# A change to a kernel

A Trainium2 kernel in raw Bass. Each change is traced through the code before it is run; then its result is given, and at the end why.

## The inputs

From the reference program:

~~~python
kernel_name = 'mk_conv_preact_d1_conv_nchw256_e9570a'
_drawn_inputs = setup_inputs
def setup_inputs(seed: int = 0):
    np.random.seed(seed)
    _w = jnp.asarray
    def _rec_inputs():
        import jax
        import jax.numpy as jnp
        _gk = jax.random.key(seed)
        x = -7.109e-05 + 0.9999 * jax.random.normal(jax.random.fold_in(_gk, 1), (16, 256, 128, 128), jnp.float32)
        return x
    x = _rec_inputs()
    def _L0_conv_setup():
        import jax, jax.numpy as jnp
        import numpy as np
        POS_IDX = np.array([0, 2, 4, 10, 14, 20, 22, 24])
        NEG_IDX = np.array([6, 7, 8, 11, 13, 16, 17, 18])
        def _build_rpdc_kernel(weight):
            C = weight.shape[0]
            w = weight.reshape(C, 1, 9)
            tap = w[:, :, 1:]
            buf = jnp.zeros((C, 1, 25), dtype=weight.dtype)
            buf = buf.at[:, :, POS_IDX].set(tap)
            buf = buf.at[:, :, NEG_IDX].set(-tap)
            return buf.reshape(C, 1, 5, 5)
        key = jax.random.key(seed)
        kx, kw = jax.random.split(key)
        x = jax.random.normal(kx, (16, 256, 128, 128), dtype=jnp.float32)
        weight = jax.random.normal(kw, (256, 1, 3, 3), dtype=jnp.float32) * 0.1
        return {'x': x, 'weight': weight}
    _L0_conv_all = _L0_conv_setup()
    _L0_conv_in = {k: v for k, v in _L0_conv_all.items() if k in ('weight', )}
    del _L0_conv_all
    return {
        "x": x,
        "L0_conv_weight": _L0_conv_in["weight"],
    }
def setup_inputs(seed=0):
    import zlib
    import numpy as np
    out = dict(_drawn_inputs(seed))
    spreads = {}
    factors = {}
    for name, (base, spread) in spreads.items():
        noise = np.random.default_rng([zlib.crc32(name.encode()), seed]).standard_normal(out[name].shape)
        drawn = base * np.exp(spread * noise) if base else spread * noise
        out[name] = jnp.asarray(drawn.astype(out[name].dtype))
    for name, factor in factors.items():
        out[name] = (out[name] * factor).astype(out[name].dtype)
    return out
~~~

## The kernel

This version passes the check below.

~~~python
from contextlib import ExitStack
import numpy as np
import concourse.bass as bass
from concourse import mybir
F32 = mybir.dt.float32
F32R = mybir.dt.float32r
ALU = mybir.AluOpType
ACT = mybir.ActivationFunctionType
P = 128
BLK = 32
QR = P // BLK
HALO = 2
OUTW = BLK - 2 * HALO
TAPS = 8
PERIOD = 5
DH = 5
DIAGS = DH + QR - 1
CG = 8
QB = 4
SLOTS = 4
PAIRS = CG // 2
RING = 4
AHEAD = 3
STAGGERED = PAIRS - 1
SLOT_BUFFER = [0, 1, 0, 2]
REUSE = [2, PAIRS, 2, PAIRS]
BANKS = 2
EPS = 1e-5
POS = [0, 2, 4, 10, 14, 20, 22, 24]
NEG = [6, 7, 8, 11, 13, 16, 17, 18]
SCALE_STEPS = ["inverse", "square", "ratio", "scale"]
def after(t, step):
    return t * len(SCALE_STEPS) + (SCALE_STEPS.index(step) + 1)
def preact_conv(nc, x, taps, tap_select, band_mask, out):
    B, C, H, W = x.shape
    G = C // CG
    assert H == P and B // QB == SLOTS
    NBLK = -(-W // OUTW)
    WP = NBLK * OUTW
    GAP = WP - W
    ROWS = QB * NBLK
    IS = BLK + 2
    HALF = ROWS // 2 * BLK
    REPS = -(-OUTW // PERIOD)
    NJ = DH * PERIOD
    N_ALL = CG * H * W
    x_q = x.rearrange("(k b) (g c) (i q) w -> g k b q i c w", b=QB, c=CG, q=QR)
    out_q = out.rearrange("(k b) (g c) (i q) w -> g k b q i c w", b=QB, c=CG, q=QR)
    with ExitStack() as ctx:
        def sb(name, shape, dt=F32):
            return ctx.enter_context(nc.sbuf_tensor(name, shape, dt))
        def sem(name):
            return ctx.enter_context(nc.semaphore(name))
        SLOT = CG * QB * WP + 2 * HALO
        xt = sb("xt", [P, SLOTS, SLOT])
        patches = sb("patches", [P, max(SLOT_BUFFER) + 1, 2 * ROWS, IS])
        hi = sb("hi", [P, RING, 2 * ROWS, IS], F32R)
        lo = sb("lo", [P, RING, 2 * ROWS, IS], F32R)
        z = sb("z", [P, 2, QB, CG // 2 * NBLK, BLK])
        bands = sb("bands", [P, CG, 2, 3 * QR, BLK], F32R)
        periods = sb("periods", [P, C, NJ])
        per_hi = sb("per_hi", [P, CG, DIAGS * PERIOD], F32R)
        per_lo = sb("per_lo", [P, CG, DIAGS * PERIOD], F32R)
        mask = sb("mask", [P, REPS * PERIOD])
        ones = sb("ones", [P, P])
        eps = sb("eps", [P, 1])
        sum_x = sb("sum_x", [P, 2, QB])
        sum_d2 = sb("sum_d2", [P, 2, QB])
        mean = sb("mean", [P, SLOTS, QB])
        var = sb("var", [P, QB])
        root = sb("root", [P, QB])
        inverse = sb("inverse", [P, QB])
        square = sb("square", [P, QB])
        ratio = sb("ratio", [P, QB])
        spare = sb("spare", [P, 1])
        scale = sb("scale", [P, SLOTS, QB])
        scratch = xt[0:TAPS, SLOTS - 2:SLOTS].rearrange("p k n -> p (k n)")
        select_t = scratch[:, 0:NJ * P].rearrange("t (j k) -> t j k", j=NJ)
        taps_t = scratch[:, NJ * P:NJ * P + C]
        conv = ctx.enter_context(nc.psum_tensor("conv", [P, BANKS, 2, 512], F32))
        mean_ps = ctx.enter_context(nc.psum_tensor("mean_ps", [P, 512], F32))
        var_ps = ctx.enter_context(nc.psum_tensor("var_ps", [P, 512], F32))
        unused = ctx.enter_context(nc.psum_tensor("unused", [P, CG, W], F32))
        loaded = [sem(f"loaded{k}") for k in range(SLOTS)]
        stored = sem("stored")
        consts_in = sem("consts_in")
        ones_set = sem("ones_set")
        zeros_set = sem("zeros_set")
        period_made = sem("period_made")
        period_kept = sem("period_kept")
        per_hi_made = sem("per_hi_made")
        per_lo_made = sem("per_lo_made")
        band_made = sem("band_made")
        sum_made = sem("sum_made")
        d2_made = sem("d2_made")
        mean_summed = sem("mean_summed")
        d2_summed = sem("d2_summed")
        mean_made = sem("mean_made")
        root_made = sem("root_made")
        scale_step = sem("scale_step")
        border_set = sem("border_set")
        patches_made = sem("patches_made")
        ends_set = sem("ends_set")
        hi_made = sem("hi_made")
        lo_made = sem("lo_made")
        conv_made = sem("conv_made")
        bank_free = sem("bank_free")
        added = sem("added")
        def x_cols(k, first, n):
            at = xt[:, k, HALO + first:HALO + first + 1]
            return bass.AP(tensor=at.tensor, offset=at.offset, ap=[at.ap[0], [CG * WP, QB], [WP, CG], [1, n]])
        def slot_image(k, b):
            return x_cols(k, 0, W)[:, b]
        def bands_of(c, part):
            e = 0 if c // 2 == STAGGERED else QR - HALO
            return bands[:, c, part, e:e + DIAGS, 0:REPS * PERIOD].rearrange("p e (a r) -> p e a r", r=PERIOD)
        def repeated(v):
            return v.rearrange("p (e r) -> p e r", r=PERIOD).unsqueeze(2).broadcast_to([P, DIAGS, REPS, PERIOD])
        def mask_of():
            return mask[:, :].rearrange("p (a r) -> p a r", r=PERIOD).unsqueeze(1)\
                .broadcast_to([P, DIAGS, REPS, PERIOD])
        def per_parts():
            for q in range(QR):
                for channels, e in ((slice(0, 2 * STAGGERED), q), (slice(2 * STAGGERED, CG), (q + HALO) % QR)):
                    yield slice(q * BLK, (q + 1) * BLK), channels, slice(e * PERIOD, e * PERIOD + NJ)
        PER_PARTS = 2 * QR
        periods_g = periods[:, :, :].rearrange("p (g c) j -> p g c j", c=CG)
        block = ctx.enter_context(nc.Block())
        @block.sync
        def _(sp):
            def load(g, k):
                for b in range(QB):
                    for q in range(QR):
                        sp.dma_start(slot_image(k, b)[q * BLK:(q + 1) * BLK], x_q[g, k, b, q])\
                            .then_inc(loaded[k], 16)
            def store(g, k):
                t = g * SLOTS + k
                for b in range(QB):
                    sp.wait_ge(added, (t * 2 + 1) * QB + b + 1)
                    for q in range(QR):
                        sp.dma_start(out_q[g, k, b, q], slot_image(k, b)[q * BLK:(q + 1) * BLK])\
                            .then_inc(stored, 16)
                sp.wait_ge(stored, (t * 16 + 16) * QB * QR)
            sp.dma_start(select_t, tap_select).then_inc(consts_in, 16)
            sp.dma_start(taps_t, taps).then_inc(consts_in, 16)
            sp.dma_start(mask[:, :], band_mask).then_inc(consts_in, 16)
            for k in range(SLOTS):
                if k == SLOTS - 2:
                    sp.wait_ge(period_made, NJ)
                load(0, k)
            with sp.Fori(0, G - 1) as g:
                for k in range(SLOTS):
                    store(g, k)
                    load(g + 1, k)
            for k in range(SLOTS):
                store(G - 1, k)
        @block.tensor
        def _(pe):
            pe.wait_ge(consts_in, 48)
            for j in range(NJ):
                if j >= 2 * BANKS:
                    pe.wait_ge(period_kept, j - 2 * BANKS + 1)
                nc.tensor.matmul(conv[:, j // 2 % BANKS, j % 2, 0:C], select_t[:, j, :], taps_t,
                                 start=True, stop=True).then_inc(period_made, 1)
            pe.wait_ge(ones_set, 2)
            def mean_sum(t, k):
                pe.wait_ge(sum_made, t * QB + QB)
                nc.tensor.matmul(mean_ps[:, 0:QB], ones[:, :], sum_x[:, k % 2, :], start=True, stop=True)\
                    .then_inc(mean_summed, 1)
            def d2_sum(t, k):
                pe.wait_ge(d2_made, t * QB + QB)
                nc.tensor.matmul(var_ps[:, 0:QB], ones[:, :], sum_d2[:, k % 2, :], start=True, stop=True)\
                    .then_inc(d2_summed, 1)
            def quads(g, first, last):
                for k in range(SLOTS):
                    t = g * SLOTS + k
                    for c in range(CG):
                        if k == 0:
                            pe.wait_ge(band_made, (g * CG + c + 1) * 2)
                        if c % 2 == 0:
                            pe.wait_ge(lo_made, t * PAIRS + c // 2 + 1)
                        pe.wait_ge(bank_free, t * CG + c + 1)
                        if c // 2 == STAGGERED:
                            windows = [(0, 1), (QR, 0)]
                        else:
                            windows = [(0, 2), (QR, 1), (2 * QR, 0)]
                        products = [(*window, *parts) for window in windows
                                    for parts in ((0, hi), (0, lo), (1, hi))]
                        for n, (e, place, part, moving) in enumerate(products):
                            pair = moving[:, (k * PAIRS + c // 2) % RING].rearrange("p (b n) i -> p b n i", b=QB)
                            for half in range(2):
                                mm = nc.tensor.matmul(
                                    conv[:, c % BANKS, half, 0:HALF],
                                    bands[:, c, part, e:e + QR, :],
                                    pair[:, half * (QB // 2):(half + 1) * (QB // 2),
                                         c % 2 * NBLK:(c % 2 + 1) * NBLK, place:place + BLK],
                                    start=(n == 0), stop=(n == len(products) - 1))
                        mm.then_inc(conv_made, 1)
                        if c == 0:
                            d2_sum(t, k)
                        if c == 0 and not (last and k + 1 >= SLOTS):
                            mean_sum(t + 1, k + 1)
            mean_sum(0, 0)
            quads(0, True, False)
            with pe.Fori(1, G - 1) as g:
                quads(g, False, False)
            quads(G - 1, False, True)
        @block.scalar
        def _(act):
            def sums(t, g, k, images):
                act.wait_ge(loaded[k % SLOTS], (g * 16 + 16) * QB * QR)
                for b in images:
                    if b > 0:
                        act.wait_ge(sum_made, t * QB + b)
                    elif not isinstance(t, int) or t > 0:
                        act.wait_ge(d2_made, t * QB)
                    nc.scalar.activation(unused[:, :, :], slot_image(k % SLOTS, b), ACT.Identity,
                                         accum_out=sum_x[:, k % 2, b:b + 1]).then_inc(sum_made, 1)
            def make_mean(t, k):
                act.wait_ge(mean_summed, t + 1)
                nc.scalar.activation(mean[:, k % SLOTS, :], mean_ps[:, 0:QB], ACT.Identity, scale=1.0 / N_ALL)\
                    .then_inc(mean_made, 1)
            def set_border(t, k):
                act.wait_ge(mean_made, t + 1)
                m = mean[:, k % SLOTS, :].unsqueeze(2).unsqueeze(3)
                nc.scalar.activation(x_cols(k % SLOTS, W, GAP), m.broadcast_to([P, QB, CG, GAP]), ACT.Identity)\
                    .then_inc(border_set, 1)
                act.wait_ge(border_set, t * 2 + 1)
                nc.scalar.activation(x_cols(k % SLOTS, -HALO, HALO)[:, :, 0:1], m.broadcast_to([P, QB, 1, HALO]),
                                     ACT.Identity).then_inc(border_set, 1)
            def squares(t, k, images):
                act.wait_ge(mean_made, t + 1)
                for b in images:
                    if b > 0:
                        act.wait_ge(d2_made, t * QB + b)
                    nc.scalar.activation(unused[:, :, :], slot_image(k % SLOTS, b), ACT.Square,
                                         bias=mean[:, k % SLOTS, b:b + 1], scale=-1.0,
                                         accum_out=sum_d2[:, k % 2, b:b + 1]).then_inc(d2_made, 1)
            def take_root(t, first):
                act.wait_ge(d2_summed, t + 1)
                if not first:
                    act.wait_ge(scale_step, after(t - 1, "scale"))
                nc.scalar.activation(var[:, :], var_ps[:, 0:QB], ACT.Identity, bias=eps[:, :], scale=1.0 / N_ALL)\
                    .then_inc(root_made, 1)
                nc.scalar.activation(root[:, :], var_ps[:, 0:QB], ACT.Sqrt, bias=eps[:, :], scale=1.0 / N_ALL)\
                    .then_inc(root_made, 1)
            def ends(n, p, k, quad):
                if not isinstance(n, int) or n >= REUSE[p]:
                    act.wait_ge(lo_made, n - REUSE[p] + 1)
                act.wait_ge(mean_made, quad + 1)
                m = mean[:, k % SLOTS, :].unsqueeze(2).unsqueeze(3).broadcast_to([P, QB, 2 * NBLK, 2])
                v = patches[:, SLOT_BUFFER[p]].rearrange("p (b n) i -> p b n i", b=QB)
                if p != STAGGERED:
                    nc.scalar.activation(v[:, :, :, 0:IS:IS - 1], m, ACT.Identity).then_inc(ends_set, 1)
                else:
                    for part, place in ((slice(0, HALO * BLK), BLK), (slice(HALO * BLK, P), 0)):
                        nc.scalar.activation(v[part, :, :, place:place + 1], m[part, :, :, 0:1], ACT.Identity)\
                            .then_inc(ends_set, 1)
            def split_hi(n, slot, quad):
                p = slot % PAIRS
                if p in (0, 1, STAGGERED):
                    ends(n, p, slot // PAIRS, quad)
                    act.wait_ge(ends_set, quad * 4 + p + 1)
                act.wait_ge(patches_made, n + 1)
                if not isinstance(n, int) or n >= RING:
                    act.wait_ge(bank_free, (n - RING) * 2 + 2 + BANKS)
                used = BLK + 1 if p == STAGGERED else IS
                nc.scalar.activation(hi[:, slot % RING, :, 0:used], patches[:, SLOT_BUFFER[p], :, 0:used],
                                     ACT.Identity).then_inc(hi_made, 1)
            def round_periods(g):
                if not isinstance(g, int) or g >= 1:
                    act.wait_ge(band_made, g * CG * 2)
                    act.wait_ge(per_lo_made, g * PER_PARTS)
                for part, channels, at in per_parts():
                    nc.scalar.activation(per_hi[part, channels, at], periods_g[part, g, channels],
                                         ACT.Identity).then_inc(per_hi_made, 1)
            def quads(g, first, last):
                nc.scalar.activation(spare[:, :], ones[:, 0:1], ACT.Sqrt)
                for k in range(SLOTS):
                    t = g * SLOTS + k
                    ahead = not (last and k + 1 >= SLOTS)
                    for p in range(PAIRS):
                        if not (last and k * PAIRS + p + AHEAD >= SLOTS * PAIRS):
                            split_hi(t * PAIRS + p + AHEAD, k * PAIRS + p + AHEAD, t + (p + AHEAD) // PAIRS)
                        half = range(p % 2 * (QB // 2), (p % 2 + 1) * (QB // 2))
                        if p == 0:
                            take_root(t, first and k == 0)
                        if p == 0 and ahead:
                            make_mean(t + 1, k + 1)
                            set_border(t + 1, k + 1)
                        if p < 2 and ahead:
                            squares(t + 1, k + 1, half)
                        if p >= 2 and not (last and k + 2 >= SLOTS):
                            sums(t + 2, g + (k + 2) // SLOTS, k + 2, half)
                    if k == SLOTS - 2 and not last:
                        round_periods(g + 1)
            act.wait_ge(zeros_set, SLOTS + 3)
            act.wait_ge(period_kept, NJ)
            round_periods(0)
            sums(0, 0, 0, range(QB))
            make_mean(0, 0)
            set_border(0, 0)
            squares(0, 0, range(QB))
            for n in range(AHEAD):
                split_hi(n, n, 0)
            sums(1, 0, 1, range(QB))
            quads(0, True, False)
            with act.Fori(1, G - 1) as g:
                quads(g, False, False)
            quads(G - 1, False, True)
        @block.gpsimd
        def _(pool):
            for k in range(SLOTS - 2):
                nc.gpsimd.memset(xt[:, k, CG * QB * WP:], 0.0).then_inc(zeros_set, 1)
            nc.gpsimd.memset(per_hi[:, :, :].bitcast(F32), 0.0).then_inc(zeros_set, 1)
            nc.gpsimd.memset(per_lo[:, :, :].bitcast(F32), 0.0).then_inc(zeros_set, 1)
            def rest_of_periods(g):
                if not isinstance(g, int) or g >= 1:
                    pool.wait_ge(band_made, g * CG * 2)
                    pool.wait_ge(lo_made, (g * SLOTS - 1) * PAIRS + AHEAD)
                for n, (part, channels, at) in enumerate(per_parts()):
                    if n > 0:
                        pool.wait_ge(per_lo_made, g * PER_PARTS + n)
                    pool.wait_ge(per_hi_made, g * PER_PARTS + n + 1)
                    nc.gpsimd.tensor_tensor(per_lo[part, channels, at], periods_g[part, g, channels],
                                            per_hi[part, channels, at].bitcast(F32), ALU.subtract)\
                        .then_inc(per_lo_made, 1)
            def make_bands(g, p):
                pool.wait_ge(per_lo_made, (g + 1) * PER_PARTS)
                for c in (2 * p, 2 * p + 1):
                    for part, per in enumerate((per_hi, per_lo)):
                        nc.gpsimd.tensor_tensor(bands_of(c, part), mask_of(), repeated(per[:, c, :].bitcast(F32)),
                                                ALU.mult).then_inc(band_made, 1)
            def rest(n, slot):
                p = slot % PAIRS
                pool.wait_ge(hi_made, n + 1)
                used = BLK + 1 if p == STAGGERED else IS
                nc.gpsimd.tensor_tensor(lo[:, slot % RING, :, 0:used], patches[:, SLOT_BUFFER[p], :, 0:used],
                                        hi[:, slot % RING, :, 0:used].bitcast(F32), ALU.subtract)\
                    .then_inc(lo_made, 1)
            def quads(g, first, last):
                for k in range(SLOTS):
                    t = g * SLOTS + k
                    if k == SLOTS - 1 and not last:
                        rest_of_periods(g + 1)
                        pool.wait_ge(per_lo_made, (g + 2) * PER_PARTS)
                    for p in range(PAIRS):
                        n, slot = t * PAIRS + p + AHEAD, k * PAIRS + p + AHEAD
                        if not (last and slot >= SLOTS * PAIRS):
                            rest(n, slot)
                        if k == SLOTS - 1 and not last and p >= 2:
                            pool.wait_ge(conv_made, t * CG + 2 * (p - 1))
                            make_bands(g + 1, p - 2)
                        if k == 0 and p < 2 and not first:
                            pool.wait_ge(conv_made, t * CG)
                            make_bands(g, p + 2)
            pool.wait_ge(consts_in, 48)
            pool.wait_ge(period_made, NJ)
            for k in range(SLOTS - 2, SLOTS):
                nc.gpsimd.memset(xt[:, k, CG * QB * WP:], 0.0).then_inc(zeros_set, 1)
            pool.wait_ge(zeros_set, SLOTS + 3)
            rest_of_periods(0)
            for p in range(PAIRS):
                make_bands(0, p)
            for n in range(AHEAD):
                rest(n, n)
            quads(0, True, False)
            with pool.Fori(1, G - 1) as g:
                quads(g, False, False)
            quads(G - 1, False, True)
        @block.vector
        def _(dve):
            SECOND_ADDS = {1: [0], 2: [1], 3: [2, 3]}
            FIRST_ADDS = {5: [0, 1, 2], 7: [3]}
            def scale_of(t, k, step):
                if step == "inverse":
                    dve.wait_ge(root_made, t * 2 + 2)
                    nc.vector.reciprocal(inverse[:, :], root[:, :]).then_inc(scale_step, 1)
                if step == "square":
                    dve.wait_ge(scale_step, after(t, "inverse"))
                    nc.vector.scalar_tensor_tensor(out=square[:, :], in0=inverse[:, :], scalar=-0.5, in1=inverse[:, :],
                                                   op0=ALU.mult, op1=ALU.mult).then_inc(scale_step, 1)
                if step == "ratio":
                    dve.wait_ge(scale_step, after(t, "square"))
                    nc.vector.tensor_tensor(ratio[:, :], square[:, :], var[:, :], ALU.mult).then_inc(scale_step, 1)
                if step == "scale":
                    dve.wait_ge(scale_step, after(t, "ratio"))
                    nc.vector.scalar_tensor_tensor(out=scale[:, k % SLOTS, :], in0=ratio[:, :], scalar=1.5,
                                                   in1=inverse[:, :], op0=ALU.add, op1=ALU.mult)\
                        .then_inc(scale_step, 1)
            def to_patches(n, slot, quad):
                k, c = slot // PAIRS % SLOTS, slot % PAIRS * 2
                p = slot % PAIRS
                if not isinstance(n, int) or n >= REUSE[p]:
                    dve.wait_ge(lo_made, n - REUSE[p] + 1)
                dve.wait_ge(border_set, quad * 2 + 2)
                first = xt[:, k, c * WP:c * WP + 1]
                src = bass.AP(tensor=first.tensor, offset=first.offset,
                              ap=[first.ap[0], [CG * WP, QB], [OUTW, 2 * NBLK], [1, BLK]])
                v = patches[:, SLOT_BUFFER[p]]
                if p != STAGGERED:
                    nc.vector.transpose(v[:, :, 1:1 + BLK], src).then_inc(patches_made, 1)
                else:
                    nc.vector.transpose(v[0:HALO * BLK, :, 0:BLK], src[0:HALO * BLK])
                    nc.vector.transpose(v[HALO * BLK:P, :, 1:1 + BLK], src[HALO * BLK:P]).then_inc(patches_made, 1)
            def from_patches(t, k, c, first):
                dve.wait_ge(conv_made, t * CG + c + 1)
                if c == 0:
                    if not (first and k == 0):
                        dve.wait_ge(added, (t * 2 - 1) * QB)
                if c == CG // 2:
                    if not (first and k == 0):
                        dve.wait_ge(added, t * 2 * QB)
                at = c % (CG // 2) * NBLK
                dst = z[:, c // (CG // 2), :, at:at + NBLK, :]
                nc.vector.transpose(dst, conv[:, c % BANKS, :, 0:HALF]).then_inc(bank_free, 1)
            def add(t, k, half, b):
                if half == 0 and b == 0:
                    dve.wait_ge(scale_step, after(t, "scale"))
                dve.wait_ge(bank_free, t * CG + (half + 1) * (CG // 2) + BANKS)
                at = (b * CG + half * (CG // 2)) * WP + HALO
                result = xt[:, k, at:at + CG // 2 * WP].rearrange("p (n w) -> p n w", w=OUTW)
                nc.vector.scalar_tensor_tensor(out=result, in0=z[:, half, b, :, 0:OUTW], scalar=scale[:, k, b:b + 1],
                                               in1=result, op0=ALU.mult, op1=ALU.add).then_inc(added, 1)
            def quads(g, first, last):
                for k in range(SLOTS):
                    t = g * SLOTS + k
                    for c in range(CG):
                        if c % 2 == 0 and not (last and k * PAIRS + c // 2 + AHEAD >= SLOTS * PAIRS):
                            to_patches(t * PAIRS + c // 2 + AHEAD, k * PAIRS + c // 2 + AHEAD,
                                       t + (c // 2 + AHEAD) // PAIRS)
                        from_patches(t, k, c, first)
                        if c == 3:
                            scale_of(t, k, "square")
                        for b in SECOND_ADDS.get(c, ()) if not (first and k == 0) else ():
                            add(t - 1, (k - 1) % SLOTS, 1, b)
                        for b in FIRST_ADDS.get(c, ()):
                            add(t, k, 0, b)
                        if c == 2:
                            scale_of(t, k, "inverse")
                        if c == 3:
                            scale_of(t, k, "ratio")
                        if c == 4:
                            scale_of(t, k, "scale")
                if last:
                    for b in range(QB):
                        add(t, k, 1, b)
            nc.vector.memset(bands[:, :, :, :, :].bitcast(F32), 0.0).then_inc(zeros_set, 1)
            nc.vector.memset(ones[:, :], 1.0).then_inc(ones_set, 1)
            nc.vector.memset(eps[:, :], EPS).then_inc(ones_set, 1)
            dve.wait_ge(consts_in, 48)
            for j in range(NJ):
                dve.wait_ge(period_made, j + 1)
                nc.vector.tensor_copy(periods[:, :, j], conv[:, j // 2 % BANKS, j % 2, 0:C]).then_inc(period_kept, 1)
            for n in range(AHEAD):
                to_patches(n, n, 0)
            dve.sem_inc(bank_free, BANKS)
            quads(0, True, False)
            with dve.Fori(1, G - 1) as g:
                quads(g, False, False)
            quads(G - 1, False, True)
def tap_selection():
    s = np.zeros((TAPS, DH, PERIOD, QR, BLK), np.float32)
    for d in range(DH):
        for r in range(PERIOD):
            for wi in range(BLK):
                at = 5 * (DH - 1 - d) + (wi - r) % PERIOD
                if at in POS:
                    s[POS.index(at), d, r, :, wi] = 1.0
                if at in NEG:
                    s[NEG.index(at), d, r, :, wi] = -1.0
    return s.reshape(TAPS, DH * PERIOD, P)
def band_positions():
    m = np.zeros((QR, BLK, -(-OUTW // PERIOD) * PERIOD), np.float32)
    for wi in range(BLK):
        m[:, wi, max(0, wi - 2 * HALO):min(OUTW, wi + 1)] = 1.0
    return m.reshape(P, -1)
def kernel(x, L0_conv_weight):
    import numpy as _np
    import concourse.bacc as _bacc
    from concourse import mybir as _mybir
    from concourse.bass_utils import run_bass_kernel_spmd as _run
    nc = _bacc.Bacc("TRN2", target_bir_lowering=False, num_devices=1)
    arrays = {
        "x_dram": _np.ascontiguousarray(x),
        "taps_dram": _np.ascontiguousarray(_np.asarray(L0_conv_weight).reshape(-1, TAPS + 1)[:, 1:].T),
        "tap_select_dram": tap_selection(),
        "band_mask_dram": band_positions(),
    }
    args = [nc.dram_tensor(n, a.shape, _mybir.dt.from_np(a.dtype), kind="ExternalInput").ap()
            for n, a in arrays.items()]
    out = nc.dram_tensor("out_dram", arrays["x_dram"].shape, _mybir.dt.float32, kind="ExternalOutput").ap()
    preact_conv(nc, *args, out)
    r = _run(nc, [arrays], core_ids=[0])
    return r.results[0]["out_dram"]
~~~

## The check

Each version is built for the chip and then run in the instruction-level simulator with its race detector on. The run must end, and the outputs must be finite and agree with the reference within bounds. A version can fail by a data race, a semaphore race, a deadlock, NaN or inf, wrong values, a read of memory that it has not written, or a refusal by the build. The simulator fills memory that was never written with NaN and refuses most reads of bytes that still belong to an earlier tile.

## Change 1, to the kernel above

~~~diff
--- before.py
+++ after.py
@@ -21,7 +21,7 @@
 PAIRS = CG // 2
 RING = 4
 AHEAD = 3
-STAGGERED = PAIRS - 1
+STAGGERED = CG - 1
 SLOT_BUFFER = [0, 1, 0, 2]
 REUSE = [2, PAIRS, 2, PAIRS]
 BANKS = 2
@@ -112,7 +112,7 @@
         def slot_image(k, b):
             return x_cols(k, 0, W)[:, b]
         def bands_of(c, part):
-            e = 0 if c // 2 == STAGGERED else QR - HALO
+            e = 0 if c == STAGGERED else QR - HALO
             return bands[:, c, part, e:e + DIAGS, 0:REPS * PERIOD].rearrange("p e (a r) -> p e a r", r=PERIOD)
         def repeated(v):
             return v.rearrange("p (e r) -> p e r", r=PERIOD).unsqueeze(2).broadcast_to([P, DIAGS, REPS, PERIOD])
@@ -121,7 +121,7 @@
                 .broadcast_to([P, DIAGS, REPS, PERIOD])
         def per_parts():
             for q in range(QR):
-                for channels, e in ((slice(0, 2 * STAGGERED), q), (slice(2 * STAGGERED, CG), (q + HALO) % QR)):
+                for channels, e in ((slice(0, STAGGERED), q), (slice(STAGGERED, CG), (q + HALO) % QR)):
                     yield slice(q * BLK, (q + 1) * BLK), channels, slice(e * PERIOD, e * PERIOD + NJ)
         PER_PARTS = 2 * QR
         periods_g = periods[:, :, :].rearrange("p (g c) j -> p g c j", c=CG)
@@ -180,7 +180,7 @@
                         if c % 2 == 0:
                             pe.wait_ge(lo_made, t * PAIRS + c // 2 + 1)
                         pe.wait_ge(bank_free, t * CG + c + 1)
-                        if c // 2 == STAGGERED:
+                        if c == STAGGERED:
                             windows = [(0, 1), (QR, 0)]
                         else:
                             windows = [(0, 2), (QR, 1), (2 * QR, 0)]
@@ -248,25 +248,28 @@
                 if not isinstance(n, int) or n >= REUSE[p]:
                     act.wait_ge(lo_made, n - REUSE[p] + 1)
                 act.wait_ge(mean_made, quad + 1)
-                m = mean[:, k % SLOTS, :].unsqueeze(2).unsqueeze(3).broadcast_to([P, QB, 2 * NBLK, 2])
+                m = mean[:, k % SLOTS, :].unsqueeze(2).unsqueeze(3)
                 v = patches[:, SLOT_BUFFER[p]].rearrange("p (b n) i -> p b n i", b=QB)
-                if p != STAGGERED:
-                    nc.scalar.activation(v[:, :, :, 0:IS:IS - 1], m, ACT.Identity).then_inc(ends_set, 1)
-                else:
-                    for part, place in ((slice(0, HALO * BLK), BLK), (slice(HALO * BLK, P), 0)):
-                        nc.scalar.activation(v[part, :, :, place:place + 1], m[part, :, :, 0:1], ACT.Identity)\
-                            .then_inc(ends_set, 1)
+                if p != STAGGERED // 2:
+                    nc.scalar.activation(v[:, :, :, 0:IS:IS - 1], m.broadcast_to([P, QB, 2 * NBLK, 2]),
+                                         ACT.Identity).then_inc(ends_set, 1)
+                    return
+                nc.scalar.activation(v[:, :, 0:NBLK, 0:IS:IS - 1], m.broadcast_to([P, QB, NBLK, 2]), ACT.Identity)\
+                    .then_inc(ends_set, 1)
+                for part, places in ((slice(0, HALO * BLK), slice(BLK, IS)), (slice(HALO * BLK, P), slice(0, 1))):
+                    nc.scalar.activation(v[part, :, NBLK:, places],
+                                         m.broadcast_to([P, QB, NBLK, places.stop - places.start])[part],
+                                         ACT.Identity).then_inc(ends_set, 1)
             def split_hi(n, slot, quad):
                 p = slot % PAIRS
-                if p in (0, 1, STAGGERED):
+                if p != 2:
                     ends(n, p, slot // PAIRS, quad)
-                    act.wait_ge(ends_set, quad * 4 + p + 1)
+                    act.wait_ge(ends_set, quad * 5 + (5 if p == 3 else p + 1))
                 act.wait_ge(patches_made, n + 1)
                 if not isinstance(n, int) or n >= RING:
                     act.wait_ge(bank_free, (n - RING) * 2 + 2 + BANKS)
-                used = BLK + 1 if p == STAGGERED else IS
-                nc.scalar.activation(hi[:, slot % RING, :, 0:used], patches[:, SLOT_BUFFER[p], :, 0:used],
-                                     ACT.Identity).then_inc(hi_made, 1)
+                nc.scalar.activation(hi[:, slot % RING], patches[:, SLOT_BUFFER[p]], ACT.Identity)\
+                    .then_inc(hi_made, 1)
             def round_periods(g):
                 if not isinstance(g, int) or g >= 1:
                     act.wait_ge(band_made, g * CG * 2)
@@ -291,17 +294,19 @@
                         if p < 2 and ahead:
                             squares(t + 1, k + 1, half)
                         if p >= 2 and not (last and k + 2 >= SLOTS):
-                            sums(t + 2, g + (k + 2) // SLOTS, k + 2, half)
+                            sums(t + 2, g + (k + 2) // SLOTS, k + 2, range(QB - 1) if p == 2 else range(QB - 1, QB))
                     if k == SLOTS - 2 and not last:
                         round_periods(g + 1)
+            sums(0, 0, 0, range(QB))
             act.wait_ge(zeros_set, SLOTS + 3)
             act.wait_ge(period_kept, NJ)
             round_periods(0)
-            sums(0, 0, 0, range(QB))
+            act.wait_ge(ones_set, 2)
             make_mean(0, 0)
             set_border(0, 0)
+            split_hi(0, 0, 0)
             squares(0, 0, range(QB))
-            for n in range(AHEAD):
+            for n in range(1, AHEAD):
                 split_hi(n, n, 0)
             sums(1, 0, 1, range(QB))
             quads(0, True, False)
@@ -310,6 +315,7 @@
             quads(G - 1, False, True)
         @block.gpsimd
         def _(pool):
+            nc.gpsimd.memset(bands[:, :, :, :, :].bitcast(F32), 0.0).then_inc(zeros_set, 1)
             for k in range(SLOTS - 2):
                 nc.gpsimd.memset(xt[:, k, CG * QB * WP:], 0.0).then_inc(zeros_set, 1)
             nc.gpsimd.memset(per_hi[:, :, :].bitcast(F32), 0.0).then_inc(zeros_set, 1)
@@ -334,10 +340,8 @@
             def rest(n, slot):
                 p = slot % PAIRS
                 pool.wait_ge(hi_made, n + 1)
-                used = BLK + 1 if p == STAGGERED else IS
-                nc.gpsimd.tensor_tensor(lo[:, slot % RING, :, 0:used], patches[:, SLOT_BUFFER[p], :, 0:used],
-                                        hi[:, slot % RING, :, 0:used].bitcast(F32), ALU.subtract)\
-                    .then_inc(lo_made, 1)
+                nc.gpsimd.tensor_tensor(lo[:, slot % RING], patches[:, SLOT_BUFFER[p]],
+                                        hi[:, slot % RING].bitcast(F32), ALU.subtract).then_inc(lo_made, 1)
             def quads(g, first, last):
                 for k in range(SLOTS):
                     t = g * SLOTS + k
@@ -360,16 +364,20 @@
                 nc.gpsimd.memset(xt[:, k, CG * QB * WP:], 0.0).then_inc(zeros_set, 1)
             pool.wait_ge(zeros_set, SLOTS + 3)
             rest_of_periods(0)
-            for p in range(PAIRS):
-                make_bands(0, p)
-            for n in range(AHEAD):
-                rest(n, n)
+            make_bands(0, 0)
+            rest(0, 0)
+            make_bands(0, 1)
+            rest(1, 1)
+            make_bands(0, 2)
+            rest(2, 2)
+            make_bands(0, 3)
             quads(0, True, False)
             with pool.Fori(1, G - 1) as g:
                 quads(g, False, False)
             quads(G - 1, False, True)
         @block.vector
         def _(dve):
+            BEFORE_FROM = (2, 4)
             SECOND_ADDS = {1: [0], 2: [1], 3: [2, 3]}
             FIRST_ADDS = {5: [0, 1, 2], 7: [3]}
             def scale_of(t, k, step):
@@ -394,15 +402,19 @@
                 if not isinstance(n, int) or n >= REUSE[p]:
                     dve.wait_ge(lo_made, n - REUSE[p] + 1)
                 dve.wait_ge(border_set, quad * 2 + 2)
-                first = xt[:, k, c * WP:c * WP + 1]
-                src = bass.AP(tensor=first.tensor, offset=first.offset,
-                              ap=[first.ap[0], [CG * WP, QB], [OUTW, 2 * NBLK], [1, BLK]])
-                v = patches[:, SLOT_BUFFER[p]]
-                if p != STAGGERED:
-                    nc.vector.transpose(v[:, :, 1:1 + BLK], src).then_inc(patches_made, 1)
+                v = patches[:, SLOT_BUFFER[p]].rearrange("p (b n) i -> p b n i", b=QB)
+                def channels(c, count):
+                    first = xt[:, k, c * WP:c * WP + 1]
+                    return bass.AP(tensor=first.tensor, offset=first.offset,
+                                   ap=[first.ap[0], [CG * WP, QB], [OUTW, count * NBLK], [1, BLK]])
+                if p != STAGGERED // 2:
+                    nc.vector.transpose(v[:, :, :, 1:1 + BLK], channels(c, 2)).then_inc(patches_made, 1)
                 else:
-                    nc.vector.transpose(v[0:HALO * BLK, :, 0:BLK], src[0:HALO * BLK])
-                    nc.vector.transpose(v[HALO * BLK:P, :, 1:1 + BLK], src[HALO * BLK:P]).then_inc(patches_made, 1)
+                    nc.vector.transpose(v[:, :, 0:NBLK, 1:1 + BLK], channels(c, 1))
+                    rows01, rows23 = slice(0, HALO * BLK), slice(HALO * BLK, P)
+                    nc.vector.transpose(v[rows01, :, NBLK:, 0:BLK], channels(c + 1, 1)[rows01])
+                    nc.vector.transpose(v[rows23, :, NBLK:, 1:1 + BLK], channels(c + 1, 1)[rows23])\
+                        .then_inc(patches_made, 1)
             def from_patches(t, k, c, first):
                 dve.wait_ge(conv_made, t * CG + c + 1)
                 if c == 0:
@@ -426,10 +438,13 @@
                 for k in range(SLOTS):
                     t = g * SLOTS + k
                     for c in range(CG):
+                        if c not in BEFORE_FROM:
+                            from_patches(t, k, c, first)
                         if c % 2 == 0 and not (last and k * PAIRS + c // 2 + AHEAD >= SLOTS * PAIRS):
                             to_patches(t * PAIRS + c // 2 + AHEAD, k * PAIRS + c // 2 + AHEAD,
                                        t + (c // 2 + AHEAD) // PAIRS)
-                        from_patches(t, k, c, first)
+                        if c in BEFORE_FROM:
+                            from_patches(t, k, c, first)
                         if c == 3:
                             scale_of(t, k, "square")
                         for b in SECOND_ADDS.get(c, ()) if not (first and k == 0) else ():
@@ -445,7 +460,6 @@
                 if last:
                     for b in range(QB):
                         add(t, k, 1, b)
-            nc.vector.memset(bands[:, :, :, :, :].bitcast(F32), 0.0).then_inc(zeros_set, 1)
             nc.vector.memset(ones[:, :], 1.0).then_inc(ones_set, 1)
             nc.vector.memset(eps[:, :], EPS).then_inc(ones_set, 1)
             dve.wait_ge(consts_in, 48)
~~~

### Trace

1. The hunks, in order.
   - `STAGGERED` goes from 3 (a pair index) to 7 (a channel).
   - `bands_of` tests `c`.
   - `per_parts` splits channels 0..6 and 7.
   - The PE's `windows` test is on `c`.
   - `ends` on ACT writes `patches` with 1, 1 and 3 increments of `ends_set` for p = 0, 1, 3.
   - `split_hi` waits `quad * 5 + ...` and copies the full width of 34 into `hi`.
   - `sums` for t+2 go three images at p = 2 and one at p = 3.
   - The ACT start: `sums(0, ...)` comes first, a wait on `ones_set` is added, and `split_hi(0, 0, 0)` precedes `squares`.
   - The `bands` memset moves from DVE to Pool.
   - `rest` on Pool takes the full width into `lo`.
   - The Pool start interleaves `make_bands` and `rest`.
   - `to_patches` on DVE uses three transposes for p = 3.
   - `from_patches` precedes `to_patches` except at c = 2 and 4.

2. Sizes: NBLK = 5, WP = 140, GAP = 12, IS = 34, ROWS = 20, DIAGS = 8. `patches` has three buffers, each 40 by 34 per partition.

3. Bands. Does channel 6 find all its diagonals? It now uses windows 0:4, 4:8 and 8:12. `bands_of(6, part)` fills positions 2:10. Positions 0, 1, 10 and 11 hold the zeros of `nc.gpsimd.memset(bands[...]...)`. Channel 7 uses e = 0 and fills 0:8, and windows (0, 1) and (4, 0) read 0:8. `per_parts` writes channels `slice(0, 7)` at e = q and channel 7 at (q + 2) % 4. It still yields 8 parts, which matches `PER_PARTS`. The arithmetic closes.

4. `zeros_set`. Pool now gives 1 for `bands`, 2 for `xt` tails, 2 for `per_hi` and `per_lo`, then 2 more tails, 7 in all. The former count was 6 from Pool and 1 from DVE. Both waits are `SLOTS + 3` = 7, so all memsets must have landed. Pool passes its own wait before `make_bands`, so the zeros are ordered before the multiplied bands. The PE's `band_made` wait follows. No early meeting of the wait is possible.

5. The ACT start. Does `sums(0, ...)` before the `zeros_set` wait read a tail being memset? `slot_image(0, b)` ends at 2 + 31*140 + 128 = 4470, and the tail starts at 4480, so they are disjoint. `set_border` does touch 4480..4481, but it follows the `zeros_set` wait of 7. `eps` and `ones` are covered by `act.wait_ge(ones_set, 2)`.

6. Start-up cycle check.
   - `split_hi(0)` needs `patches_made` 1, from `to_patches(0)` after `border_set` 2, which is already issued.
   - `to_patches(2)` needs `lo_made` 1, from `rest(0, 0)`, which needs `hi_made` 1 and `make_bands(0, 0)`.
   - `make_bands(0, 0)` needs `per_lo_made` 8, from `rest_of_periods(0)`.
   - `rest(1, 1)` needs `split_hi(1)`, which ACT reaches after `squares`, and those wait only on `mean_made` and their own `d2_made`.
   
   No cycle.

7. DVE order in the steady state. At c = 0, `from_patches` waits `conv_made` t*8+1. The PE's channel 0 needs `lo_made` t*4+1, whose patch was moved earlier (three ahead), and `bank_free` t*8+1, met by the two seeded counts. Then `to_patches(t*4+3)` follows. At c = 6 the PE needs `bank_free` t*8+7, which is the two seeds plus channels 0..4 of this quad. It also needs `lo_made` t*4+4, whose patch moved at c = 0. ACT's `split_hi(t*4+6)` at p = 3 waits `bank_free` t*8+8, given by channel 5. No wait closes a loop.

8. `sums`. For t = 2, p = 2 gives images 0, 1, 2 and p = 3 gives image 3. Image 3 waits `sum_made` 2*4+3 = 11, the third increment of that quad. Image 0 waits `d2_made` 8, which the squares of quad 1 at p = 0, 1 give. `sum_x[:, 0]` was read by `mean_sum` of quad 0 well before, and ACT saw that through `mean_summed`. Ordered.

9. `ends_set`. Quad 0 gives 1 (p = 0), 1 (p = 1), 3 (p = 3); waits are 1, 2 and 5. Quad 1 waits 6, 7 and 10. All come from ACT, in order. The count agrees with the code.

10. Coverage of `patches` for p = 3. `SLOT_BUFFER[3]` is 2, and no other p uses buffer 2.
    - Channel 6 (rows `0:NBLK`): `v[:, :, 0:NBLK, 0:IS:IS - 1]` writes columns 0 and 33 and the transpose writes 1..32. Full.
    - Channel 7, partitions 0..63: the transpose `v[rows01, :, NBLK:, 0:BLK]` writes 0..31, and `slice(BLK, IS)` writes 32 and 33. Full.
    - Channel 7, partitions 64..127: the transpose writes `1:1 + BLK`, that is 1..32, and `slice(0, 1)` writes 0. Column 33 is left.

11. Does anything else write that column? The writers of `patches` are `ends` and `to_patches` only. No memset of `patches` exists in any queue, and buffers 0 and 1 lie at other addresses. So column 33 of channel 7, partitions 64..127, four images by five blocks, is never written.

12. Is it read? Before, `used = BLK + 1` held the pair at columns 0..32. Now `nc.scalar.activation(hi[:, slot % RING], patches[:, SLOT_BUFFER[p]], ACT.Identity)` takes all 34. The first such read is `split_hi(3, 3, 0)`, at k = 0, p = 0 of the first `quads` on ACT. `rest` on Pool then subtracts the same columns into `lo`.

13. Would the bad column reach an output? Channel 7's windows have place 1 (columns 1..32) and place 0 (columns 0..31), so column 33 stays out of its matmuls. Ring slot 3 is used only by p = 3 (four pairs, RING = 4), and channel 6 has its own rows. The output could therefore be numerically right. The read itself still happens, of bytes filled with NaN, and the copy carries NaN into `hi`.

14. Remaining operands. `channels(c, 1)` gives [P, 20, 32] data through pattern [QB][NBLK][BLK], [P, 4, 5, 32], equal to its destination. With count 2 it is [P, 4, 10, 32]. Partition slices start at 0 and 64. The broadcast `m` is cut by `[part]` to 64 partitions. The three transposes sit on the strict-FIFO DVE queue with the increment on the last, as the Trainium skill describes VectorE's queue in its PSUM page. These stand.

15. Weighing. Semaphore counts, band positions and start-up order all close. One fault is certain on every schedule: the full-width copy in `split_hi(3, 3, 0)` reads column 33 of partitions 64..127, which no instruction writes. Its visible form may be the NaN filling, but the cause is a read of unwritten memory. The forecast is a failure by such a read, at the first pair 3.

Verdict before the run: it reads memory that it has not written, or goes out of bounds (chance of passing: 4 in 100).

### Result

The version read memory that it had not written, or went out of bounds.

~~~text
RuntimeError: Attempt to read data for sbuf tensor patches (id: 7) accessed memory that's partially uninitialized
~~~

## Trying a fix

Steps 10 to 12 found this fault. The message's tensor `patches` (id 7) is partially uninitialized at column 33 of channel 7, partitions 64..127. The full-width `split_hi(3, 3, 0)` likely made the refused read. `ends` must fill columns 0 and 33 there, which also covers the same-width `rest` read.

~~~diff
--- before.py
+++ after.py
@@ -257,7 +257,8 @@
                 nc.scalar.activation(v[:, :, 0:NBLK, 0:IS:IS - 1], m.broadcast_to([P, QB, NBLK, 2]), ACT.Identity)\
                     .then_inc(ends_set, 1)
-                for part, places in ((slice(0, HALO * BLK), slice(BLK, IS)), (slice(HALO * BLK, P), slice(0, 1))):
+                for part, places in ((slice(0, HALO * BLK), slice(BLK, IS)),
+                                     (slice(HALO * BLK, P), slice(0, IS, IS - 1))):
                     nc.scalar.activation(v[part, :, NBLK:, places],
-                                         m.broadcast_to([P, QB, NBLK, places.stop - places.start])[part],
+                                         m.broadcast_to([P, QB, NBLK, 2])[part],
                                          ACT.Identity).then_inc(ends_set, 1)
             def split_hi(n, slot, quad):
~~~

Both partition halves now receive two border columns, so with the transposes all 34 columns of buffer 2 are written before `hi_made` and `lo_made`. Column 33 holds a finite mean and stays outside channel 7's windows 0..31 and 1..32. `ends_set` still rises by 5 per quad, and no space is added. The remaining risk is a second fault that the early stop hid, such as a race in the reordered queues; the traced waits make that unlikely. Chance of passing: 90 in 100.

The patched version passed the check.

The patched version passed the check and was not run on a chip. The run confirms that no unwritten read is left there and that no hidden second fault stopped it. The patch ends the refused read by writing column 33; it adds no wait and keeps the full-width copies. By the code no matmul of channel 7 uses that column, so the patch changes no output and only satisfies the check. It gives up only the narrower border write on partitions 64..127. A single memset of `patches` buffer 2 before the first pair 3, ordered before its other writes, would be another place.

## Why change 1 failed

The rule is the check's own: a copy's read must not touch bytes never written, whether or not its result is used later. Before the change, `used = BLK + 1` protected both reads of pair 3, in `split_hi` and in `rest`, by holding them to columns 0..32.

By the code only the checker objects (not run on a chip): the unwritten column of `hi` and `lo` never enters channel 7's matmuls.

The trace in hindsight. The cause was reached before the run. Steps 10 to 12 decided it, and step 13 rightly kept the spare column apart from the output. The last clause of step 13, that the copy carries NaN into `hi`, is not borne out: the run stopped with an error at a read.

The result confirms the unwritten read in `patches`. The patched version, with only that column added, supports the counts of steps 3 to 9 for the simulator. Step 7 is incomplete in one count: after quad 0 the two seeds alone do not reach `bank_free` t*8+1, which also needs the transposes through channel 6 of the quad before. They are issued earlier on the DVE queue, so no cycle follows. Step 14 rests the two unsignalled transposes on queue order; the simulator's pass does not settle their completion on a chip.

To carry over. When a change widens a copy from a trimmed width to the whole buffer, count for each partition range and each column which instruction writes it, even for columns no later matmul uses.
